# A change to a kernel

A Trainium2 kernel in raw Bass. Each change is traced through the code before it is run; then its result is given, and at the end why.

## The inputs

From the reference program:

~~~python
kernel_name = 'mk_sandwich_d2_jaxref_r8_5a8083'
~~~

The reference program's inputs, by name, type and shape:

~~~text
L0_attn_x: float32 [8, 512, 128]
L0_attn_norm_w: float32 [128]
L0_attn_v_w: float32 [128, 128]
L0_attn_v_b: float32 [128]
L0_attn_mx_w: float32 [512, 128]
L0_attn_mx_b: float32 [512]
L0_attn_h_w: float32 [128, 128]
L0_attn_h_b: float32 [128]
L0_attn_gamma: float32 [2, 128]
L0_attn_beta: float32 [2, 128]
L0_attn_alpha_rb: float32 [1, 128]
L0_attn_beta_rb: float32 [1, 128]
L0_attn_xproj_w: float32 [40, 128]
L0_attn_dt_w: float32 [128, 8]
L0_attn_dt_b: float32 [128]
L0_attn_A_log: float32 [128, 16]
L0_attn_D_p: float32 [128]
L0_ffn_w_gate: int32 [384, 128]
L0_ffn_w_up: int32 [384, 128]
L0_ffn_w_down: int32 [128, 384]
L1_attn_Wq: float32 [128, 128]
L1_attn_bq: float32 [128]
L1_attn_Wk: float32 [128, 128]
L1_attn_bk: float32 [128]
L1_attn_Wv: float32 [128, 128]
L1_attn_bv: float32 [128]
L1_attn_Wo: float32 [128, 128]
L1_attn_bo: float32 [128]
L1_attn_W_cross: float32 [16, 8, 8]
L1_attn_shift_weights: float32 [16, 4]
L1_attn_gate: float32 [16]
L1_ffn_wqkv: float32 [2, 128, 1536]
L1_ffn_q_scale: float32 [2, 64]
L1_ffn_k_scale: float32 [2, 64]
L1_ffn_wo: float32 [2, 512, 128]
L1_ffn_ln_g: float32 [2, 128]
L1_ffn_ln_b: float32 [2, 128]
L1_ffn_w1: float32 [2, 128, 682]
L1_ffn_b1: float32 [2, 682]
L1_ffn_w2: float32 [2, 341, 128]
L1_ffn_b2: float32 [2, 128]
~~~

## The kernel

This version passes the check below. Parts that the changes do not touch are left out, as marked.

~~~python
from contextlib import ExitStack
import math
import numpy as np
import concourse.bass as bass
from concourse import mybir
ALU = mybir.AluOpType
ACT = mybir.ActivationFunctionType
AX = mybir.AxisListType
F32 = mybir.dt.float32
BF16 = mybir.dt.bfloat16
I32 = mybir.dt.int32
U16 = mybir.dt.uint16
P = 128
BATCH, SEQ, DIM = 8, 512, 128
NJ = SEQ // P
STREAMS = 2
STATES = 16
# ... lines 18 to 20 left out
HEADS, HEAD_DIM = 16, 8
PAIRS = HEADS // 2
# ... lines 23 to 25 left out
DEPTH, LHEADS, LDIM, WINDOW = 2, 8, 64, 64
# ... lines 27 to 73 left out
class PsumRing:
# ... lines 75 to 80 left out
    def take(self, pe, name, freed_by):
        slot = self.n % self.slots
        self.n += 1
        for s, value in self.freed[slot]:
            pe.wait_ge(s, value)
        self.freed[slot] = freed_by
        self.where[name] = [slot, None]
        return self.psum[:, slot, :]
    def full(self, ins, name):
        self.groups += 1
        self.where[name][1] = self.groups
        ins.then_inc(self.done, 1)
    def read(self, eng, name):
        slot, value = self.where[name]
        eng.wait_ge(self.done, value)
        return self.psum[:, slot, :]
def build(nc, x_d, colp_d, rowp_d, wts_d, ints_d, cst_d, tab_d, bcst_d, ones_d, out_d, iterations=BATCH // STREAMS):
    ctx = ExitStack()
    with ctx:
        def sb(name, shape, dt=F32):
            return ctx.enter_context(nc.sbuf_tensor(name, shape, dt))
        sems = {}
        def sem(name):
            if name not in sems:
                sems[name] = ctx.enter_context(nc.semaphore(name))
            return sems[name]
        split_scratch = nc.dram_tensor("split_scratch", (STREAMS, 2, SPLITS, P, SEQ), BF16, kind="Internal").ap()
        max_scratch = nc.dram_tensor("max_scratch", (STREAMS, PARTS, HEADS, SEQ), BF16, kind="Internal").ap()
        colp = sb("colp", [P, NCOLS])
        rowp = sb("rowp", [P, NROWS])
        wts = sb("wts", [P, NWTS])
        cst = sb("cst", [P, NCST])
        bcst = sb("bcst", [P, NBCST], BF16)
# ... lines 114 to 120 stand in the diff
        mix = sb("mix", [P, P])
        stats = sb("stats", [P, STREAMS, NJ, 6])
        mv = sb("mv", [P, STREAMS, 8, NJ, 2])
        lnv = sb("lnv", [P, STREAMS, 8, NJ])
        rstd = sb("rstd", [P, STREAMS, 8, NJ])
        rms = sb("rms", [P, STREAMS, 6, NJ])
        small = sb("small", [P, 128])
        sm1 = sb("sm1", [P, STREAMS, 4, 4])
        neg_max = sb("neg_max", [P, STREAMS, NJ, HEADS])
# ... lines 130 to 136 stand in the diff
        lmax = sb("lmax", [P, 2, LHEADS])
        lsum = sb("lsum", [P, 2, LHEADS])
        psum = ctx.enter_context(nc.psum_tensor("psum", [P, 4, 1024], F32))
        long_acc = psum[:, 3, :]
        def col(name, i=0, rows=P):
            a = COLS[name][0] + i
            return colp[0:rows, a:a + 1]
        def row(name, i=0, w=128):
            a = ROWS[name][0] + i * w
            return rowp[:, a:a + w]
        def row4(name, i=0):
            return row(name, i).unsqueeze(1).to_broadcast([P, NJ, 128])
        def wt(name, a=0, w=128, rows=P):
# ... lines 150 to 156 left out
        def bconst(name, a=0, w=128, rows=P):
            a += BCST[name][0]
            return bcst[0:rows, a:a + w]
        def A(s, i, n=1):
            return arena[:, s, i:i + n, :].rearrange("p a n -> p (a n)")
        def blocks(ap, w=128):
            return ap.rearrange("p (j d) -> p j d", d=w)
        ident = const("ident")
# ... lines 165 to 167 left out
        with nc.Block() as block:
            @block.sync
            def _(sp):
# ... lines 171 to 174 left out
                sp.dma_start(rowp[:, :], rowp_d.to_broadcast([P, NROWS])).then_inc(loaded, 16)
                sp.dma_start(A(0, 0, 3)[:, 0:1152].bitcast(I32), ints_d).then_inc(loaded, 16)
                sp.dma_start(wts[:, :], wts_d).then_inc(loaded, 16)
                sp.dma_start(A(1, 0, 3), tab_d).then_inc(loaded, 16)
# ... lines 179 to 185 stand in the diff
                act.wait_ge(sem("params_loaded"), 112)
                nc.scalar.activation(small[:, 0:1], col("gate"), ACT.Sigmoid).then_inc(sem("param_funcs"), 1)
                nc.scalar.activation(small[:, 16:32], colp[:, COLS["A_log"][0]:COLS["A_log"][1]],
                                     ACT.Exp).then_inc(sem("param_funcs"), 1)
# ... lines 190 to 196 left out
            def _(dve):
                steps = [0]
                def step(ins):
                    steps[0] += 1
                    ins.then_inc(sem("param_step"), 1)
                    dve.wait_ge(sem("param_step"), steps[0])
# ... lines 203 to 205 left out
                nc.vector.scalar_tensor_tensor(out=A(0, 4)[:, 0:256], in0=table_in("cos0"), scalar=col("alpha"),
                                               in1=A(0, 6)[:, 0:256], op0=ALU.mult, op1=ALU.add).then_inc(sem("bias_operands"), 1)
                nc.vector.scalar_tensor_tensor(out=A(0, 5)[:, 0:256], in0=table_in("cos0"), scalar=col("beta_rb"),
                                               in1=A(0, 7)[:, 0:256], op0=ALU.mult, op1=ALU.add).then_inc(sem("bias_operands"), 1)
# ... lines 210 to 233 left out
                step(nc.vector.scalar_tensor_tensor(out=small[:, 48:56], in0=W, scalar=small[:, 1:2],
                                                    in1=small[:, 40:48], op0=ALU.mult, op1=ALU.add))
                step(nc.vector.tensor_tensor(blocks(mix[:, :], 8), blocks(const("blocks"), 8),
                                             small[:, 48:56].unsqueeze(1).to_broadcast([P, HEADS, 8]), ALU.mult))
                dve.wait_ge(sem("bias_products"), 1)
                step(nc.vector.tensor_copy(score_bias[:, :], psum[:, 0, 0:384]))
                for a in (0, 256):
                    step(nc.vector.tensor_tensor(score_bias[:, a:a + 128], score_bias[:, a:a + 128], const("causal"), ALU.add))
        x_v = x_d.rearrange("(i s) (j p) d -> i s p j d", s=STREAMS, p=P)
        out_v = out_d.rearrange("(i s) (j p) d -> i s p j d", s=STREAMS, p=P)
        layernorms = STREAMS
        units = [(s, j) for s in range(STREAMS) for j in range(NJ)]
# ... lines 246 to 262 stand in the diff
        sems.clear()
        body = nc.Block()
        with body as block:
            ring = PsumRing(psum, 3, sem("products"))
            @block.tensor
            def _(pe):
                take, full = ring.take, ring.full
                mm = nc.tensor.matmul
                def transposes(name, s, src, ready, freed):
                    pe.wait_ge(*ready)
                    ps = take(pe, (name, s), freed)
                    for j in range(NJ):
                        ins = nc.tensor.transpose(ps[:, j * 128:(j + 1) * 128], src[:, j * 128:(j + 1) * 128], ident)
                    full(ins, (name, s))
                for s in range(STREAMS):
                    transposes("xrT", s, A(s, XR), (sem("xr"), s + 1), [(sem("xrT"), s + 1)])
                for s in range(STREAMS):
                    pe.wait_ge(sem("xrT"), s + 1)
                    u = A(s, XRT)
                    ps = take(pe, ("bcdt", s), [(sem("bc_low"), s + 1), (sem("dt_low"), s + 1)])
                    mm(ps[0:96, 0:512], wt("bc_w", 0, 96), u, start=True, stop=True)
                    full(mm(ps[0:RANK, 512:1024], wt("dtl_w", 0, RANK), u, start=True, stop=True), ("bcdt", s))
                for s in range(STREAMS):
                    pe.wait_ge(sem("dt_low"), s + 1)
                    ps = take(pe, ("dt", s), [(sem("sp_z"), s + 1)])
                    full(mm(ps[:, 0:512], wt("dt_w", rows=RANK), A(s, DTLOW)[0:RANK, :], start=True, stop=True), ("dt", s))
                    ps = take(pe, ("v", s), [(sem("v_raw"), s + 1)])
                    for j in range(NJ):
# ... lines 291 to 310 stand in the diff
                    ps = take(pe, ("zr", s), [(sem("z"), s + 1), (sem("r"), s + 1)])
                    mm(ps[:, 0:512], wt("mx_w", 128), m, start=True, stop=True)
                    full(mm(ps[:, 512:1024], wt("mx_w", 256), m, start=True, stop=True), ("zr", s))
                    ps = take(pe, ("u", s), [(sem("u_raw"), s + 1)])
                    for j in range(NJ):
                        ins = mm(ps[:, j * 128:(j + 1) * 128], m[:, j * 128:(j + 1) * 128], wt("mx_w", 0), start=True, stop=True)
                    full(ins, ("u", s))
                for s in range(STREAMS):
                    pe.wait_ge(sem("qk_cols"), 2 * (s + 1))
                    ps = take(pe, ("scores", s), [(sem("scores_biased"), s + 1)])
# ... lines 321 to 327 left out
                for s in range(STREAMS):
                    pe.wait_ge(sem("probs"), s + 1)
                    ps = take(pe, ("probsT", s), [(sem("probsT"), s + 1)])
# ... lines 331 to 336 left out
                for s in range(STREAMS):
                    pe.wait_ge(sem("probsT"), s + 1)
                    pe.wait_ge(sem("v_rows"), s + 1)
                    ps = take(pe, ("av", s), [(sem("hr"), s + 1)])
                    v, pt = A(s, VAL), A(s, PROB_T, 2)
# ... lines 342 to 349 left out
                for s in range(STREAMS):
                    pe.wait_ge(sem("hr"), s + 1)
                    ps = take(pe, ("h", s), [(sem("h_raw"), s + 1)])
# ... lines 353 to 359 left out
                for s in range(STREAMS):
                    pe.wait_ge(sem("fxT"), s + 1)
                    for c in range(HIDDEN_CHUNKS):
                        ps = take(pe, ("gu", s, c), [(sem("fh"), s * 3 + c + 1)])
                        mm(ps[:, 0:512], ffw_gate[:, c, :], A(s, FXNT), start=True, stop=True)
                        full(mm(ps[:, 512:1024], ffw_up[:, c, :], A(s, FXNT), start=True, stop=True), ("gu", s, c))
                for s in range(STREAMS):
                    pe.wait_ge(sem("fh"), 3 * (s + 1))
                    ps = take(pe, ("down", s), [(sem("fo"), s + 1)])
# ... lines 369 to 373 left out
                for s in range(STREAMS):
                    transposes("axT", s, A(s, AXN), (sem("axn"), s + 1), [(sem("axT"), s + 1)])
                for s in range(STREAMS):
                    pe.wait_ge(sem("axT"), s + 1)
                    ps = take(pe, ("QK", s), [(sem("QT"), s + 1), (sem("k_parts"), s + 1)])
                    mm(ps[:, 0:512], wt("Wq"), A(s, AXNT), start=True, stop=True)
                    full(mm(ps[:, 512:1024], wt("Wk"), A(s, AXNT), start=True, stop=True), ("QK", s))
                    ps = take(pe, ("V", s), [(sem("v_ext"), s + 1)])
# ... lines 382 to 385 left out
                    pe.wait_ge(sem("QT"), s + 1)
                    ps = take(pe, ("QG", s), [(sem("q_parts"), s + 1)])
# ... lines 388 to 391 left out
                for s in range(STREAMS):
                    pe.wait_ge(sem(f"stacked{s}"), 16 * 6)
                    for j in range(NJ):
                        keys = (j + 1) * 128
                        for p in range(PAIRS):
                            i = (s * NJ + j) * PAIRS + p
                            ps = take(pe, ("s1", s, j, p), [(sem("row_max"), i + 1)])
                            for e in range(2):
                                mm(ps[:, e * 512:e * 512 + keys], stack(s, QSTK, e, STACK)[:, p, j * 128:keys],
                                   stack(s, KSTK, e, STACK)[:, p, 0:keys], start=True, stop=False)
                            for e in range(2):
                                ins = mm(ps[:, e * 512 + j * 128:e * 512 + keys], identb, bconst("causal"), start=False, stop=True)
                            full(ins, ("s1", s, j, p))
                for s in range(STREAMS):
                    pe.wait_ge(sem("nm_parts"), s + 1)
                    ps = take(pe, ("nmT", s), [(sem("nm_cols"), s + 1)])
                    for j in range(NJ):
                        ins = nc.tensor.transpose(ps.bitcast(BF16)[0:PARTS * HEADS, j * 128:(j + 1) * 128], nm_parts[:, s, j, :], identb)
# ... lines 410 to 430 stand in the diff
                            i = (s * PAIRS + p) * NJ + jk
                            ps = take(pe, ("s2", s, p, jk), [(sem("exps"), i + 1)])
                            for e in range(2):
                                mm(ps[:, e * 512:e * 512 + w], stack(s, KSTK, e, STACK + PARTS)[:, p, jk * 128:(jk + 1) * 128],
                                   stack(s, QSTK, e, STACK + PARTS)[:, p, jk * 128:SEQ], start=True, stop=False)
# ... lines 436 to 446 stand in the diff
                    for j in range(NJ):
                        ins = mm(ps[:, j * 128:(j + 1) * 128], A(s, AOT)[:, j * 128:(j + 1) * 128], wt("Wo"), start=True, stop=True)
                    full(ins, ("proj", s))
                for l in range(DEPTH):
# ... lines 451 to 456 left out
                    def qkv(u):
# ... lines 458 to 462 left out
                        ps = take(pe, ("lqk", l, u), [(sem("squares"), 2 * (lu + u + 1)), (sem("turned"), 2 * (lu + u + 1))])
                        mm(ps[:, 0:512], lhs, wts[:, wq:wq + 512], start=True, stop=True)
                        full(mm(ps[:, 512:1024], lhs, wts[:, wq + 512:wq + 1024], start=True, stop=True), ("lqk", l, u))
                        ps = take(pe, ("lv", l, u), [(sem("lv"), lu + u + 1)])
                        full(mm(ps[:, 0:512], lhs, wts[:, wq + 1024:wq + 1536], start=True, stop=True), ("lv", l, u))
                    def qk_transposes(u):
                        pe.wait_ge(sem("rotated"), 2 * (lu + u + 1))
                        ps = take(pe, ("lqkT", l, u), [(sem("lqT"), lu + u + 1), (sem("lkT"), lu + u + 1)])
# ... lines 471 to 476 left out
                    def window_scores(u):
# ... lines 478 to 480 left out
                        ps = take(pe, ("ls", l, u), [(sem("lexp"), lu + u + 1)])
# ... lines 482 to 499 left out
                    def prob_transposes(u):
                        pe.wait_ge(sem("lprobs"), lu + u + 1)
                        ps = take(pe, ("lpT", l, u), [(sem("lpT_a"), lu + u + 1), (sem("lpT_b"), lu + u + 1)])
# ... lines 503 to 506 left out
                    def window_values(u):
# ... lines 508 to 511 left out
                        ps = take(pe, ("lo", l, u), [(sem("lo"), lu + u + 1)])
                        pt = A(u % 2, LPT, 2)
# ... lines 514 to 522 left out
                    def window_project(u):
                        pe.wait_ge(sem("lo"), lu + u + 1)
                        ps = take(pe, ("lproj", l, u), [(sem("y1"), lu + u + 1)])
# ... lines 526 to 537 left out
                    for s in range(STREAMS):
                        pe.wait_ge(sem("shift2_a"), ls + s + 1)
                        pe.wait_ge(sem("shift2_b"), ls + s + 1)
                        ps = take(pe, ("mean", l, s), [(sem("centred"), ls + s + 1)])
                        full(mm(ps[:, 0:512], const("mean"), A(s, HT2), start=True, stop=True), ("mean", l, s))
                    for s in range(STREAMS):
                        pe.wait_ge(sem("centred_sq"), ls + s + 1)
                        ps = take(pe, ("var", l, s), [(sem("var_ln"), ls + s + 1)])
                        full(mm(ps[:, 0:512], const("mean"), A(s, SQF), start=True, stop=True), ("var", l, s))
                    for s in range(STREAMS):
                        pe.wait_ge(sem("hgb"), ls + s + 1)
                        for c in range(HIDDEN_CHUNKS):
                            m = HID_ROWS[c]
                            ps = take(pe, ("ag", l, s, c), [(sem("hh"), 3 * (ls + s) + c + 1)])
# ... lines 552 to 554 left out
                    for s in range(STREAMS):
                        pe.wait_ge(sem("hh"), 3 * (ls + s + 1))
                        ps = take(pe, ("w2", l, s), [(sem("y_raw"), ls + s + 1)])
# ... lines 558 to 564 left out
            def _(dve):
                steps = [0]
                def step(ins):
                    steps[0] += 1
                    ins.then_inc(sem("dve_step"), 1)
                def settle():
                    dve.wait_ge(sem("dve_step"), steps[0])
# ... lines 572 to 617 left out
                for s in range(STREAMS):
                    ps = ring.read(dve, ("dt", s))
                    ts(A(s, SPZ), ps[:, 0:512], col("dt_b"), None, ALU.add).then_inc(sem("sp_z"), 1)
                    ps = ring.read(dve, ("v", s))
                    tt(blocks(A(s, VB)), blocks(ps[:, 0:512]), row4("v_b"), ALU.add).then_inc(sem("v_raw"), 1)
                for s in range(STREAMS):
                    dve.wait_ge(sem("sp_exp"), s + 1)
                    ts(A(s, SPU), A(s, SPE), 1.0, None, ALU.add).then_inc(sem("sp_1pe"), 1)
# ... lines 626 to 634 left out
                    stt(out=A(s, DT), in0=A(s, SPZ), scalar=0.0, in1=A(s, SPL), op0=ALU.max, op1=ALU.add).then_inc(sem("dt"), 1)
                    dve.wait_ge(sem("dt"), s + 1)
                    tt(A(s, DTU), A(s, DT), A(s, XRT), ALU.mult).then_inc(sem("dtu"), 1)
                for s in range(STREAMS):
                    dve.wait_ge(sem("dtu"), s + 1)
                    def drive(n):
# ... lines 641 to 644 left out
                        tt(work[:, W_DBU + i % 2, :], A(s, DTU), ps[:, 0:512], ALU.mult).then_inc(sem("dbu"), 1)
                    drive(0)
                    for n in range(STATES):
                        i = s * STATES + n
                        dve.wait_ge(sem("da"), i + 1)
                        dve.wait_ge(sem("dbu"), i + 1)
                        if i >= 2:
                            dve.wait_ge(sem("hc"), i - 1)
                        nc.vector.tensor_tensor_scan(work[:, W_H + i % 2, :], work[:, W_DA + i % 3, :], work[:, W_DBU + i % 2, :],
                                                     0.0, ALU.mult, ALU.add).then_inc(sem("h"), 1)
# ... lines 655 to 665 stand in the diff
                    dve.wait_ge(sem("y_sig"), s + 1)
                    dve.wait_ge(sem("yd"), s + 1)
                    tt(A(s, MX), A(s, YD), A(s, YSIG), ALU.mult).then_inc(sem("mx"), 1)
                for s in range(STREAMS):
                    dve.wait_ge(sem("v_sig"), s + 1)
                    tt(A(s, VAL), A(s, VB), A(s, VSIG), ALU.mult).then_inc(sem("v_rows"), 1)
                for s in range(STREAMS):
                    ps = ring.read(dve, ("zr", s))
                    dve.wait_ge(sem("z_sig"), s + 1)
                    stt(out=A(s, ZF), in0=ps[:, 0:512], scalar=col("bz"), in1=A(s, ZSIG), op0=ALU.add,
# ... lines 676 to 679 left out
                    ts(A(s, QF), A(s, ZF), col("gamma0"), col("beta0"), ALU.mult, ALU.add).then_inc(sem("qk_cols"), 1)
                    ts(A(s, KF), A(s, ZF), col("gamma1"), col("beta1"), ALU.mult, ALU.add).then_inc(sem("qk_cols"), 1)
# ... lines 682 to 684 left out
                    tt(blocks(A(s, UB)), blocks(ps[:, 0:512]), row4("bu"), ALU.add).then_inc(sem("u_raw"), 1)
                for s in range(STREAMS):
                    ps = ring.read(dve, ("scores", s))
                    sbv = A(s, SB, 2)[:, 0:768].rearrange("p (c n) -> p c n", c=2)
                    tt(sbv, ps.rearrange("p (c n) -> p c n", c=2)[:, :, 0:384],
                       score_bias[:, :].unsqueeze(1).to_broadcast([P, 2, 384]), ALU.add).then_inc(sem("scores_biased"), 1)
# ... lines 691 to 708 left out
                for s in range(STREAMS):
                    ps = ring.read(dve, ("h", s))
                    tt(blocks(A(s, HB)), blocks(ps[:, 0:512]), row4("h_b"), ALU.add).then_inc(sem("h_raw"), 1)
# ... lines 712 to 751 left out
                for s in range(STREAMS):
                    ln_ready(4, s)
                    dve.wait_ge(sem("ln_var"), 4 * STREAMS + s + 1)
                    ln_apply(4, s, A(s, X2), A(s, AXN), None, sem("axn"))
                def parts(s, i):
                    return A(s, i, 2).bitcast(BF16).rearrange("p (c n) -> p c n", n=512)
                for s in range(STREAMS):
                    ps = ring.read(dve, ("QK", s))
                    kp = parts(s, KPARTS)
                    dve.wait_ge(sem("k_high"), s + 1)
                    stt(out=A(s, KRES), in0=ps[:, 512:1024], scalar=col("bk"), in1=kp[:, 0, :], op0=ALU.add,
                        op1=ALU.subtract).then_inc(sem("k_parts"), 1)
                    dve.wait_ge(sem("k_parts"), s + 1)
                    step(nc.vector.tensor_copy(kp[:, 1, :], A(s, KRES)))
# ... lines 766 to 773 stand in the diff
                    dve.wait_ge(sem("q_high"), s + 1)
                    tt(A(s, QRES), ps[:, 0:512], qp[:, 0, :], ALU.subtract).then_inc(sem("q_parts"), 1)
                    dve.wait_ge(sem("q_parts"), s + 1)
                    step(nc.vector.tensor_copy(qp[:, 1, :], A(s, QRES)))
                    settle()
                    tt(qp[:, 2, :], A(s, QRES), qp[:, 1, :], ALU.subtract).then_inc(sem("q_split"), 1)
                for s in range(STREAMS):
                    nm = neg_max[:, s, :, :].rearrange("p j (e a) -> p j e a", e=2)
                    for j in range(NJ):
                        for p in range(PAIRS):
# ... lines 784 to 786 left out
                    dve.wait_ge(sem("row_max"), NJ * PAIRS * (s + 1))
                    nmp = nm_parts[:, s, :, :].rearrange("p j (c h) -> p j c h", c=PARTS)
                    step(nc.vector.tensor_copy(nmp[:, :, 0, :], neg_max[:, s, :, :]))
                    settle()
                    step(tt(nm_res[:, s, :, :], neg_max[:, s, :, :], nmp[:, :, 0, :], ALU.subtract))
                    settle()
                    step(nc.vector.tensor_copy(nmp[:, :, 1, :], nm_res[:, s, :, :]))
# ... lines 794 to 808 stand in the diff
                    dve.wait_ge(sem("aout"), s + 1)
                    ln_stats(5, s, A(s, AOUT))
                for s in range(STREAMS):
                    sublayer_end(5, s, A(s, AOUT), X2, X3)
# ... lines 813 to 816 left out
                for l in range(DEPTH):
# ... lines 818 to 822 left out
                        nc.vector.tensor_copy(A(s, HT)[64:128, 1:512], ps[64:128, 0:511]).then_inc(sem("shift_b"), 1)
                    def rotate(u):
                        s, j = units[u]
                        ps = ring.read(dve, ("lqk", l, u))
# ... lines 827 to 833 stand in the diff
                            cos = tables[:, l, 2 * t, j, :].unsqueeze(1).to_broadcast([P, LHEADS, LDIM])
                            sin = tables[:, l, 2 * t + 1, j, :]
                            t1 = work[:, w + 2 + 2 * t, :].rearrange("p (h d) -> p h d", d=LDIM)
                            t2 = work[:, w + 3 + 2 * t, :].rearrange("p (h d) -> p h d", d=LDIM)
# ... lines 838 to 840 left out
                            tt(t2[:, :, 0:32], v[:, :, 32:64], sin[:, 0:32].unsqueeze(1).to_broadcast([P, LHEADS, 32]), ALU.mult)
                            ins = tt(t2[:, :, 32:64], v[:, :, 0:32], sin[:, 32:64].unsqueeze(1).to_broadcast([P, LHEADS, 32]), ALU.mult)
# ... lines 843 to 850 left out
                    def key_evac(u):
# ... lines 852 to 854 left out
                        nc.vector.tensor_copy(k[:, :, j * 128:(j + 1) * 128], blocks(ps[:, 512:1024])).then_inc(sem("lkT"), 1)
                    def maxima(u):
# ... lines 857 to 866 left out
                        nc.vector.reciprocal(lsum[:, b, :], lsum[:, b, :]).then_inc(sem("linv"), 1)
# ... lines 868 to 872 left out
                    def add_project(u):
# ... lines 874 to 876 left out
                        tt(A(s, Y1)[:, b], A(s, YA if l == 0 else YB)[:, b], ps[:, 0:128], ALU.add).then_inc(sem("y1"), 1)
# ... lines 878 to 891 left out
                    for s in range(STREAMS):
# ... lines 893 to 896 left out
                        ts(A(s, HGB), A(s, HNT), col("lg", l), col("lb", l), ALU.mult, ALU.add).then_inc(sem("hgb"), 1)
                    for s in range(STREAMS):
                        for c in range(HIDDEN_CHUNKS):
# ... lines 900 to 902 left out
                            stt(out=A(s, HH + c)[0:m, :], in0=ps[0:m, 0:512], scalar=col("b1a", 3 * l + c, m), in1=A(s, GG + c)[0:m, :],
                                op0=ALU.add, op1=ALU.mult).then_inc(sem("hh"), 1)
                    for s in range(STREAMS):
                        ps = ring.read(dve, ("w2", l, s))
                        y = A(s, YB if l == 0 else YA)
                        tt(blocks(y), blocks(ps[:, 0:512]), row4("b2", l), ALU.add).then_inc(sem("y_raw"), 1)
# ... lines 909 to 916 left out
                for s in range(STREAMS):
# ... lines 918 to 921 left out
                    tt(A(s, HT), A(s, X3), A(s, HN), ALU.add).then_inc(sem("out"), 1)
            @block.scalar
            def _(act):
                steps = [0]
                def step(ins):
                    steps[0] += 1
                    ins.then_inc(sem("act_step"), 1)
                def settle():
                    act.wait_ge(sem("act_step"), steps[0])
                fn = nc.scalar.activation
                table = nc.scalar.preload_act_table_set
                def ln_rstd(k, s):
# ... lines 934 to 936 left out
                    fn(rstd[:, s, k, :], lnv[:, s, k, :], ACT.Exp, scale=-0.5).then_inc(sem("ln_rstd"), 1)
# ... lines 938 to 940 left out
                for s in range(STREAMS):
# ... lines 942 to 944 left out
                    fn(rms[:, s, 3, :], rms[:, s, 2, :], ACT.Exp, scale=-0.5).then_inc(sem("rms"), 1)
# ... lines 946 to 952 left out
                for s in range(STREAMS):
# ... lines 954 to 956 left out
                    fn(A(s, SPE), A(s, SPE), ACT.Exp, scale=-1.0).then_inc(sem("sp_exp"), 1)
# ... lines 958 to 960 left out
                for s in range(STREAMS):
                    act.wait_ge(sem("dt"), s + 1)
                    for n_ in range(STATES):
# ... lines 964 to 966 left out
                        fn(work[:, W_DA + i % 3, :], A(s, DT), ACT.Exp, scale=col("A_log", n_)).then_inc(sem("da"), 1)
                table(SIGMOID)
                for s in range(STREAMS):
                    act.wait_ge(sem("yd"), s + 1)
# ... lines 971 to 1016 left out
                for s in range(STREAMS):
                    ps = ring.read(act, ("axT", s))
                    fn(A(s, AXNT), ps[:, 0:512], ACT.Copy).then_inc(sem("axT"), 1)
                for s in range(STREAMS):
                    ps = ring.read(act, ("QK", s))
                    fn(A(s, QT), ps[:, 0:512], ACT.Identity, bias=col("bq")).then_inc(sem("QT"), 1)
                    fn(A(s, KPARTS, 2).bitcast(BF16)[:, 0:512], ps[:, 512:1024], ACT.Identity, bias=col("bk")).then_inc(sem("k_high"), 1)
                    ps = ring.read(act, ("QG", s))
                    fn(A(s, QPARTS, 2).bitcast(BF16)[:, 0:512], ps[:, 0:512], ACT.Copy).then_inc(sem("q_high"), 1)
                for s in range(STREAMS):
                    ps = ring.read(act, ("nmT", s))
                    fn(nm_cols[:, s, :], ps.bitcast(BF16)[0:PARTS * HEADS, 0:512], ACT.Copy).then_inc(sem("nm_cols"), 1)
# ... lines 1029 to 1041 stand in the diff
                for k in (5, 6):
                    for s in range(STREAMS):
                        ln_rstd(k, s)
                for l in range(DEPTH):
# ... lines 1046 to 1050 left out
                    def squares(u):
# ... lines 1052 to 1056 left out
                        for t in (1, 0):
                            if t == 0:
                                act.wait_ge(sem("turned"), 2 * (lu + u) + 1)
                            fn(work[:, w + t, :], ps[:, t * 512:(t + 1) * 512], ACT.Square).then_inc(sem("squares"), 1)
# ... lines 1061 to 1068 left out
                        fn(invn[:, u % 4, :, :], lnss[:, u % 2, :, :], ACT.Exp, scale=-0.5).then_inc(sem("inv_norm"), 1)
                    def query_evac(u):
# ... lines 1071 to 1073 left out
                        fn(q[:, :, j * 128:(j + 1) * 128], blocks(ps[:, 0:512]), ACT.Copy).then_inc(sem("lqT"), 1)
                    def exps(u):
# ... lines 1076 to 1114 left out
                    for s in range(STREAMS):
# ... lines 1116 to 1118 left out
                        fn(A(s, RLN), A(s, RLN), ACT.Exp, scale=-0.5).then_inc(sem("var_rstd"), 1)
# ... lines 1120 to 1123 left out
                            ps = ring.read(act, ("ag", l, s, c))
                            fn(A(s, GG + c)[0:m, :], ps[0:m, 512:1024], ACT.Gelu, bias=col("b1g", 3 * l + c, m)).then_inc(sem("gelu"), 1)
                    table(LNEXP)
                for s in range(STREAMS):
# ... lines 1128 to 1133 stand in the diff
                        w = 8 * (u % 2)
                        pool.wait_ge(sem("turned"), 2 * (lu + u + 1))
                        if lu + u >= 2:
                            pool.wait_ge(sem("lkT"), lu + u - 1)
                            pool.wait_ge(sem("lqT"), lu + u - 1)
                        nc.gpsimd.tensor_tensor(work[:, w + 6, :], work[:, w + 2, :], work[:, w + 3, :],
                                                ALU.add).then_inc(sem("rotated"), 1)
                        nc.gpsimd.tensor_tensor(work[:, w + 4, :], work[:, w + 4, :], work[:, w + 5, :],
                                                ALU.add).then_inc(sem("k_sum"), 1)
                        pool.wait_ge(sem("k_sum"), lu + u + 1)
                        pool.wait_ge(sem("inv_norm"), lu + u + 1)
                        nc.gpsimd.tensor_tensor(work[:, w + 7, :].rearrange("p (h d) -> p h d", d=LDIM),
# ... lines 1146 to 1159 left out
            def _(sp):
                for s in range(STREAMS):
                    sp.dma_start(blocks(A(s, X0)), x_v[bass.ds(it, 1), s].rearrange("a p j d -> (a p) j d")).then_inc(sem(f"x_loaded{s}"), 16)
                for s in range(STREAMS):
# ... lines 1164 to 1169 left out
                    for t, dst in enumerate((QSTK, KSTK)):
                        st = A(s, dst, 4).bitcast(BF16).rearrange("p (a n) -> p a n", a=PAIRS)
                        for e in range(2):
                            sp.dma_start(st[e * 64:e * 64 + STACK],
                                         split_scratch[s, t].rearrange("c (f e a) n -> e (c f) a n", e=2, a=PAIRS)[e]).then_inc(sem(f"stacked{s}"), 16)
                            if t == 1:
                                sp.dma_start(st[e * 64 + STACK:e * 64 + STACK + PARTS].bitcast(U16), ones_d).then_inc(sem(f"stacked{s}"), 16)
                for s in range(STREAMS):
# ... lines 1178 to 1181 left out
                    for e in range(2):
                        sp.dma_start(st[e * 64 + STACK:e * 64 + STACK + PARTS], max_scratch[s, :, e * PAIRS:(e + 1) * PAIRS, :]).then_inc(sem(f"maxima_stacked{s}"), 16)
# ... lines 1184 to 1192 left out
                for s in range(STREAMS):
                    sp.wait_ge(sem("out"), s + 1)
                    sp.dma_start(out_v[bass.ds(it, 1), s].rearrange("a p j d -> (a p) j d"), blocks(A(s, HT))).then_inc(sem("stored"), 16)
                sp.wait_ge(sem("stored"), 16 * STREAMS)
        for handle in list(sems.values()):
# ... lines 1198 to 1200 left out
def pack(inp):
# ... lines 1202 to 1221 left out
    rows = {
# ... lines 1223 to 1241 left out
def constants():
# ... lines 1243 to 1262 left out
    rows = lambda v: v.reshape(NJ, P, LDIM).transpose(1, 0, 2).reshape(P, NJ * LDIM)
# ... lines 1264 to 1299 left out
~~~

## The check

Each version is built for the chip and then run in the instruction-level simulator with its race detector on. The run must end, and the outputs must be finite and agree with the reference within bounds. A version can fail by a data race, a semaphore race, a deadlock, NaN or inf, wrong values, a read of memory that it has not written, or a refusal by the build. The simulator fills memory that was never written with NaN and refuses most reads of bytes that still belong to an earlier tile. The race detector takes semaphore waits and drains, with what follows from them, as order. Queue order serves between TensorE's matmuls and transposes, except in the row-tile case below; on another engine it does not order a compute instruction's write after an earlier compute instruction's read, whatever the distance. It also counts as data races, when nothing orders them, two engines on one PSUM bank and 32-partition quadrant, reads included; two matmuls from different row tiles of one tiling mode into one bank and quadrant; and two Pool instructions in which different Q7 cores both read or both write the same 16 partitions, the cores being counted from each operand's start partition. A wait on an engine's compute instruction covers its earlier compute instructions. Most reads of SBUF or PSUM bytes last written under another tensor's name are refused, padding included.

## Change 1, to the kernel above

~~~diff
--- before.py
+++ after.py
@@ -114,7 +114,6 @@
         ffw = sb("ffw", [P, 9, 128])
         arena = sb("arena", [P, STREAMS, 24, SEQ])
         work = sb("work", [P, 16, SEQ])
-        v_ext = sb("v_ext", [P, STREAMS, NJ, HEADS, 9])
         v_prev = sb("v_prev", [P, 2, INNER])
         score_bias = sb("score_bias", [P, 384])
         tables = sb("tables", [P, DEPTH, 4, NJ, LDIM])
@@ -130,7 +129,7 @@
         nm_res = sb("nm_res", [P, STREAMS, NJ, HEADS])
         nm_parts = sb("nm_parts", [P, STREAMS, NJ, PARTS * HEADS], BF16)
         nm_cols = sb("nm_cols", [PARTS * HEADS, STREAMS, SEQ], BF16)
-        inv_sum = sb("inv_sum", [P, STREAMS, NJ, HEADS])
+        inv_sum = sb("inv_sum", [P, 2, NJ, 4])
         ssq = sb("ssq", [P, 2, 2, LHEADS])
         lnss = sb("lnss", [P, 2, 2, LHEADS])
         invn = sb("invn", [P, 4, 2, LHEADS])
@@ -179,7 +178,6 @@
                 sp.wait_ge(loaded, 112)
             @block.gpsimd
             def _(pool):
-                nc.gpsimd.memset(v_ext[:, :, :, :, 8:9], 1.0)
                 nc.gpsimd.memset(v_prev[:, :, :], 0.0)
             @block.scalar
             def _(act):
@@ -246,17 +244,23 @@
         def moves(l, u):
             s, j = units[u]
             return ((3, 4)[j % 2]) * (l * STREAMS + s) + (1, 2, 3, 4)[j]
+        def values_of(s):
+            return A(s, VE, 4).rearrange("p (j h d) -> p j h d", j=NJ, h=HEADS)
+        def probs_of(p, jk, e, a, b):
+            w = SEQ - jk * 128
+            at = (p % 3) * 2560 + (0, 1024, 1792, 2304)[jk] + e * w
+            return work[:, :, :].rearrange("p a n -> p (a n)")[:, at + a:at + b]
         X0, X1, X2, X3 = 0, 1, 0, 1
         XR, RES, XRT, VAL, DT, DTU = 1, 2, 3, 4, 5, 6
         SPZ, SPE, SPU, SPL, BCR, BCS, DTLOW, VB, VSIG = 7, 8, 9, 10, 11, 12, 13, 14, 15
         YD, YSIG, MX, ZSIG, RSIG, ZF, RF, QF, KF, UB, USIG, SB, PROB_T = 7, 8, 9, 10, 11, 12, 13, 14, 15, 16, 17, 18, 20
         HR, HB, HSIG, HO, HN = 5, 6, 10, 8, 22
         FXN, FXNT, FSIG, FG, FH, FO = 2, 3, 4, 7, 10, 13
-        AXN, AXNT, QT, QRES, KRES, QPARTS, KPARTS, QSTK, KSTK, AO, AOT, AOUT = 2, 3, 4, 5, 6, 7, 18, 10, 14, 4, 5, 6
+        AXN, AXNT, QT, QRES, KRES, QPARTS, KPARTS, QSTK, KSTK, AO, AOT, AOUT, OCOL, VE = 2, 3, 4, 5, 6, 7, 18, 10, 14, 4, 5, 6, 7, 20
         YA, Y1, YB, HT, LQT, LKT, LV = 2, 3, 23, 4, 6, 10, 14
         LP, LPT, LOT = 18, 20, 22
         HT2, CEN, SQF, RLN, HNT, HGB, GG, HH = 4, 5, 6, 7, 8, 9, 10, 13
-        W_DA, W_DBU, W_H, W_HC = 0, 3, 5, 7
+        W_DA, W_DBU, W_H, W_HC, W_SUM = 0, 3, 5, 7, 11
         loop = nc.Fori(0, iterations)
         it = ctx.enter_context(loop)
         sems_before = dict(sems)
@@ -291,20 +295,23 @@
                         ins = mm(ps[:, j * 128:(j + 1) * 128], A(s, XRT)[:, j * 128:(j + 1) * 128], wt("v_w"),
                                  start=True, stop=True)
                     full(ins, ("v", s))
+                def add_states(s, m):
+                    k = s * STATES // 2 + m
+                    pe.wait_ge(sem("pair_sum"), k + 1)
+                    mm(long_acc[:, s * 512:(s + 1) * 512], ident, work[:, W_SUM + k % 2, :],
+                       start=(m == 0), stop=(m == STATES // 2 - 1)).then_inc(sem("y_products"), 1)
                 for s in range(STREAMS):
                     pe.wait_ge(sem("bc_parts"), s + 1)
                     parts = A(s, BCS).bitcast(BF16)[0:96, 0:512]
-                    for n in range(STATES + 1):
+                    for n in range(STATES):
                         i = s * STATES + n
-                        if n < STATES:
-                            ps = take(pe, ("bc", s, n), [(sem("hc"), i + 1)])
-                            mm(ps[:, 0:512], bconst("select", n * 128, rows=96), parts, start=True, stop=True)
-                            full(mm(ps[:, 512:1024], bconst("select", (16 + n) * 128, rows=96), parts,
-                                    start=True, stop=True), ("bc", s, n))
-                        if n > 0:
-                            pe.wait_ge(sem("hc"), i)
-                            mm(long_acc[:, s * 512:(s + 1) * 512], ident, work[:, W_HC + (i - 1) % 2, :],
-                               start=(n == 1), stop=(n == STATES)).then_inc(sem("y_products"), 1)
+                        ps = take(pe, ("bc", s, n), [(sem("hc"), i + 1)])
+                        mm(ps[:, 0:512], bconst("select", n * 128, rows=96), parts, start=True, stop=True)
+                        full(mm(ps[:, 512:1024], bconst("select", (16 + n) * 128, rows=96), parts,
+                                start=True, stop=True), ("bc", s, n))
+                        if n % 2 == 1 and n >= 3:
+                            add_states(s, (n - 3) // 2)
+                    add_states(s, STATES // 2 - 1)
                 for s in range(STREAMS):
                     pe.wait_ge(sem("mx"), s + 1)
                     m = A(s, MX)
@@ -410,21 +417,27 @@
                     full(ins, ("nmT", s))
                 for s in range(STREAMS):
                     pe.wait_ge(sem(f"maxima_stacked{s}"), 32)
-                    if s > 0:
-                        pe.wait_ge(sem("ao"), s)
-                    else:
-                        pe.wait_ge(sem("yd"), STREAMS)
-                    def values(p):
-                        pe.wait_ge(sem("exps"), NJ * (s * PAIRS + p + 1))
-                        pt = work[:, 8 * (p % 2):8 * (p % 2) + 8, :].rearrange("p (k e) n -> p k e n", e=2)
-                        for e in range(2):
-                            h = e * PAIRS + p
-                            for j in range(NJ):
-                                o = (j // 2) * 512 + (j % 2) * 144 + h * 9
-                                for jk in range(j + 1):
-                                    ins = mm(long_acc[:, o:o + 9], pt[:, jk, e, (j - jk) * 128:(j - jk + 1) * 128],
-                                             v_ext[:, s, jk, h, :], start=(jk == 0), stop=(jk == j))
+                    def values(g):
+                        k = s * (HEADS // 4) + g
+                        pe.wait_ge(sem("exps"), NJ * (s * PAIRS + 2 * g + 2))
+                        if k >= 2:
+                            pe.wait_ge(sem("o_cols"), k - 1)
+                        else:
+                            pe.wait_ge(sem("yd"), STREAMS)
+                        acc = long_acc[:, (k % 2) * 512:(k % 2 + 1) * 512]
+                        for jk in range(NJ):
+                            for c in range(4):
+                                e, p = c // 2, 2 * g + c % 2
+                                ins = mm(acc[32 * c:32 * c + 32, jk * 128:512], values_of(s)[:, jk, e * PAIRS + p, :],
+                                         probs_of(s * PAIRS + p, jk, e, 0, SEQ - jk * 128), start=(jk == 0), stop=(jk == NJ - 1))
                         ins.then_inc(sem("value_products"), 1)
+                    def turn_values(g):
+                        k = s * (HEADS // 4) + g
+                        pe.wait_ge(sem("o_cols"), k + 1)
+                        ps = take(pe, ("oT", s, g), [(sem("ao_part"), k + 1)])
+                        for j in range(NJ):
+                            ins = nc.tensor.transpose(ps[:, j * 128:(j + 1) * 128], A(s, OCOL + k % 2)[:, j * 128:(j + 1) * 128], ident)
+                        full(ins, ("oT", s, g))
                     for p in range(PAIRS):
                         for jk in range(NJ):
                             w = SEQ - jk * 128
@@ -436,11 +449,14 @@
                             for e in range(2):
                                 ins = mm(ps[:, e * 512:e * 512 + 128], identb, bconst("causal_T"), start=False, stop=True)
                             full(ins, ("s2", s, p, jk))
-                        if p > 0:
-                            values(p - 1)
-                    values(PAIRS - 1)
-                for s in range(STREAMS):
-                    transposes("aoT", s, A(s, AO), (sem("ao"), s + 1), [(sem("aoT"), s + 1)])
+                        if p >= 2 and p % 2 == 0:
+                            values(p // 2 - 1)
+                        if p >= 3 and p % 2 == 1:
+                            turn_values((p - 3) // 2)
+                    values(HEADS // 4 - 1)
+                    turn_values(HEADS // 4 - 1)
+                for s in range(STREAMS):
+                    transposes("aoT", s, A(s, AO), (sem("ao_part"), HEADS // 4 * (s + 1)), [(sem("aoT"), s + 1)])
                 for s in range(STREAMS):
                     pe.wait_ge(sem("aoT"), s + 1)
                     ps = take(pe, ("proj", s), [(sem("aout"), s + 1)])
@@ -655,11 +671,11 @@
                         if n + 1 < STATES:
                             drive(n + 1)
                         ps = ring.read(dve, ("bc", s, n))
-                        if i >= 2:
-                            dve.wait_ge(sem("y_products"), i - 1)
+                        if i >= 4:
+                            dve.wait_ge(sem("pair_sum"), (i - 4) // 2 + 1)
                         dve.wait_ge(sem("h"), i + 1)
-                        tt(work[:, W_HC + i % 2, :], work[:, W_H + i % 2, :], ps[:, 512:1024], ALU.mult).then_inc(sem("hc"), 1)
-                    dve.wait_ge(sem("y_products"), STATES * (s + 1))
+                        tt(work[:, W_HC + i % 4, :], work[:, W_H + i % 2, :], ps[:, 512:1024], ALU.mult).then_inc(sem("hc"), 1)
+                    dve.wait_ge(sem("y_products"), STATES // 2 * (s + 1))
                     stt(out=A(s, YD), in0=A(s, XRT), scalar=col("D_p"), in1=long_acc[:, s * 512:(s + 1) * 512],
                         op0=ALU.mult, op1=ALU.add).then_inc(sem("yd"), 1)
                 for s in range(STREAMS):
@@ -766,8 +782,9 @@
                     settle()
                     tt(kp[:, 2, :], A(s, KRES), kp[:, 1, :], ALU.subtract).then_inc(sem("k_split"), 1)
                     ps = ring.read(dve, ("V", s))
+                    dve.wait_ge(sem("ve_ones"), s + 1)
                     for j in range(NJ):
-                        ins = tt(v_ext[:, s, j, :, 0:8], blocks(ps[:, j * 128:(j + 1) * 128], 8), blocks(row("bv"), 8), ALU.add)
+                        ins = tt(values_of(s)[:, j, :, 0:8], blocks(ps[:, j * 128:(j + 1) * 128], 8), blocks(row("bv"), 8), ALU.add)
                     ins.then_inc(sem("v_ext"), 1)
                     ps = ring.read(dve, ("QG", s))
                     qp = parts(s, QPARTS)
@@ -794,15 +811,28 @@
                     settle()
                     tt(nmp[:, :, 2, :], nm_res[:, s, :, :], nmp[:, :, 1, :], ALU.subtract).then_inc(sem("nm_parts"), 1)
                 for s in range(STREAMS):
-                    dve.wait_ge(sem("value_products"), PAIRS * (s + 1))
-                    o = long_acc.rearrange("p (b n) -> p b n", b=2)[:, :, 0:288].rearrange("p b (j h d) -> p b j h d", j=2, d=9)
-                    for b in range(2):
-                        step(nc.vector.reciprocal(inv_sum[:, s, 2 * b:2 * b + 2, :], o[:, b, :, :, 8]))
-                    settle()
-                    ao = A(s, AO).rearrange("p (j h d) -> p j h d", j=NJ, d=8)
-                    for j in range(NJ):
-                        ins = tt(ao[:, j, :, :], o[:, j // 2, j % 2, :, 0:8], inv_sum[:, s, j, :].unsqueeze(2).to_broadcast([P, HEADS, 8]), ALU.mult)
-                    ins.then_inc(sem("ao"), 1)
+                    def cols_evac(g):
+                        k = s * (HEADS // 4) + g
+                        dve.wait_ge(sem("value_products"), k + 1)
+                        if g >= 2:
+                            dve.wait_ge(sem("ao_part"), k - 1)
+                        nc.vector.tensor_copy(A(s, OCOL + k % 2), long_acc[:, (k % 2) * 512:(k % 2 + 1) * 512]).then_inc(sem("o_cols"), 1)
+                    def divide(g):
+                        k = s * (HEADS // 4) + g
+                        ps = ring.read(dve, ("oT", s, g))
+                        o = ps[:, 0:512].rearrange("p (j c d) -> p j c d", j=NJ, d=32)
+                        inv = inv_sum[:, k % 2, :, :]
+                        step(nc.vector.reciprocal(inv, o[:, :, :, 8]))
+                        settle()
+                        ao = A(s, AO).rearrange("p (j h d) -> p j h d", j=NJ, d=8)
+                        for e in range(2):
+                            h = e * PAIRS + 2 * g
+                            ins = tt(ao[:, :, h:h + 2, :], o[:, :, 2 * e:2 * e + 2, 0:8],
+                                     inv[:, :, 2 * e:2 * e + 2].unsqueeze(3).to_broadcast([P, NJ, 2, 8]), ALU.mult)
+                        ins.then_inc(sem("ao_part"), 1)
+                    for g in range(HEADS // 4):
+                        cols_evac(g)
+                        divide(g)
                 for s in range(STREAMS):
                     ps = ring.read(dve, ("proj", s))
                     tt(blocks(A(s, AOUT)), blocks(ps[:, 0:512]), row4("bo"), ALU.add).then_inc(sem("aout"), 1)
@@ -827,7 +857,7 @@
                         if lu + u >= 2:
                             dve.wait_ge(sem("rotated"), 2 * (lu + u - 1))
                         else:
-                            dve.wait_ge(sem("value_products"), PAIRS * STREAMS)
+                            dve.wait_ge(sem("value_products"), HEADS // 4 * STREAMS)
                         w = 8 * (u % 2)
                         for t in range(2):
                             v = ps[:, t * 512:(t + 1) * 512].rearrange("p (h d) -> p h d", d=LDIM)
@@ -1029,13 +1059,13 @@
                 for s in range(STREAMS):
                     for p in range(PAIRS):
                         i = s * PAIRS + p
-                        if i >= 2:
-                            act.wait_ge(sem("value_products"), i - 1)
-                        pt = work[:, 8 * (p % 2):8 * (p % 2) + 8, :].rearrange("p (k e) n -> p k e n", e=2)
+                        if i >= 3:
+                            act.wait_ge(sem("value_products"), (s * PAIRS + p - 3) // 2 + 1)
                         for jk in range(NJ):
                             ps = ring.read(act, ("s2", s, p, jk))
                             w = SEQ - jk * 128
-                            fn(pt[:, jk, :, 0:w], ps.rearrange("p (e n) -> p e n", e=2)[:, :, 0:w], ACT.Exp).then_inc(sem("exps"), 1)
+                            both = probs_of(i, jk, 0, 0, 2 * w).rearrange("p (e n) -> p e n", e=2)
+                            fn(both, ps.rearrange("p (e n) -> p e n", e=2)[:, :, 0:w], ACT.Exp).then_inc(sem("exps"), 1)
                 for s in range(STREAMS):
                     ps = ring.read(act, ("aoT", s))
                     fn(A(s, AOT), ps[:, 0:512], ACT.Copy).then_inc(sem("aoT"), 1)
@@ -1128,6 +1158,17 @@
                     ln_rstd(7, s)
             @block.gpsimd
             def _(pool):
+                for k in range(STREAMS * STATES // 2):
+                    pool.wait_ge(sem("hc"), 2 * k + 2)
+                    if k >= 2:
+                        pool.wait_ge(sem("y_products"), k - 1)
+                    nc.gpsimd.tensor_tensor(work[:, W_SUM + k % 2, :], work[:, W_HC + 2 * k % 4, :],
+                                            work[:, W_HC + (2 * k + 1) % 4, :], ALU.add).then_inc(sem("pair_sum"), 1)
+                for s in range(STREAMS):
+                    pool.wait_ge(sem("axn"), s + 1)
+                    nc.gpsimd.memset(A(s, VE, 4), 0.0).then_inc(sem("ve_zero"), 1)
+                    pool.wait_ge(sem("ve_zero"), s + 1)
+                    nc.gpsimd.memset(values_of(s)[:, :, :, 8:9], 1.0).then_inc(sem("ve_ones"), 1)
                 for l in range(DEPTH):
                     lu = l * len(units)
                     def combine(u):
~~~

### Trace

1. The hunks in diff order.
- Setup buffers: `v_ext` removed, `inv_sum` becomes [P,2,4,4], and the Pool memset of the ones column is removed from the setup block.
- Names: `values_of` is arena slots 20..23; `probs_of` packs `work`; `OCOL`=7, `VE`=20, `W_SUM`=11.
- PE scan: `add_states` reads `W_SUM`, waits `pair_sum`, and increments `y_products` 8 times per stream.
- PE values: groups of four heads go to 32-partition pieces of `long_acc`. `turn_values` takes ring entries `oT`, and `aoT` waits on `ao_part`.
- DVE scan: `W_HC` has four slots, guarded by `pair_sum`.
- DVE V: waits `ve_ones`, writes `values_of`.
- DVE end of attention: `cols_evac`, `divide`, semaphores `o_cols` and `ao_part`.
- `rotate`: the `value_products` target becomes 8.
- ACT: three probability slots and a new wait.
- Pool: pair sums, then two memsets per stream.

2. Pair sum indices. DVE writes `work[:, W_HC + i % 4, :]`, slots 7..10. Pool reads `W_HC + 2 * k % 4`, which parses as 7+((2k)%4): k=0 reads 7,8; k=1 reads 9,10; k=15 reads 9,10 for i=30,31 (30%4=2, 31%4=3). Its wait `hc` >= 2k+2 covers both. Slots 11,12 hold sums and do not overlap DA 0..2, DBU 3,4, H 5,6 or HC 7..10.

3. Is an HC slot overwritten while Pool reads it? i=4 waits `pair_sum` 1 (pair 0 held i=0,1); i=5 gives 1; i=6 gives 2; i=31 gives 14, that is k=13, which read i=26,27, and 27%4=3 is the slot written. Closed. Sum slot: k=2 waits `y_products` 1, which is the product of k=0; k=15 waits 14, which is k=13. Closed by `pool.wait_ge(sem("y_products"), k - 1)`.

4. Can the scan stall? PE emits bc 0..3, then `add_states(0)`, which needs `hc` 2; DVE reaches that from bc 0,1,2. DVE i=8 waits `pair_sum` 3, Pool k=2 waits `y_products` 1, issued after bc 3. At n=15 m=6 is issued, then m=7. DVE's `y_products` 8 and 16 match 8 products a stream. Bank s of `long_acc` is started at m=0 and stopped at m=7, while DVE reads the other stream's bank at most. The removed DVE wait on `y_products` guarded PE reads of HC, and PE no longer reads HC.

5. Value storage. `A(s, VE, 4)` is 4*512=2048 elements = 4*16*32, slots 20..23 of 24. Earlier printed users are PROB_T 20,21 and HN 22, with YB 23 only in the layers. Pool waits `axn`, an increment by DVE at sublayer 4. PROB_T is read by the PE `av` products, before `hr`, which the DVE chain to `axn` follows. HN's readers are in left-out lines; the printed names place them in sublayers before 4. KPARTS 18,19, QSTK 10..13 and KSTK 14..17 do not reach 20. Pool memset 0 is ordered before memset 1.0 by `ve_zero`.

6. Who writes all 32 columns before PE reads? Pool zeroes all, writes d=8 with 1.0, and DVE waits `ve_ones` s+1 and writes d=0..7. `values` prints no `v_ext` wait. The ring gives it: V's entry is freed by `v_ext` s+1, and the many `s1` takes reuse all three slots before any `s2`. Both counts are therefore waited on by PE. Closed by `self.freed[slot]` in `take`.

7. Probability packing. Widths 512, 384, 256, 128 doubled give starts 0, 1024, 1792, 2304 and end 2560; three give 7680 <= 8192. ACT's `both` covers both e pieces contiguously, with e at offset w, as PE reads them. ACT i=3 waits `value_products` 1 (pairs 0,1) and overwrites pair 0; i=4 waits 1, overwrites 1; i=5 waits 2; i=8 waits 3 and overwrites pair 5, held by group 2; i=15 waits 7 and overwrites pair 12, in group 6. All hold. The first three writes hit scan data, whose last Pool reads precede `pair_sum` 16, then PE, then the `s2` ring read.

8. Value matmuls. Stationary [128,32], moving [128,w], output partitions 32c..32c+31, columns jk*128..511: w = 512-128jk matches. Column starts 0/32/64/96 are the legal ones per the Trainium skill's TensorE page. At jk=0 each quadrant is started over all 512 columns. Does the start of c=1 clear c=0's bits? The skill's PSUM page makes the zero region the bank times only the written quadrants, so no. Later jk accumulate on set bits. Rows are all 128, so there is one row tile.

9. Bank reuse. Group k uses bank k%2; k=2 waits `o_cols` 1, k=7 waits 6. k=0,1 wait `yd` 2. DVE's read of bank k%2 happens only after `value_products` k+1, while PE may be in the other bank. Every element of the bank has been written, including zero rows 9..31.

10. OCOL. Slots 7,8 were QPARTS, whose DMA reads precede the `stacked` data in the left-out store waits. Within a stream, g=2 overwrites g=0's columns after `ao_part` k-1, which follows the `oT` read and so the transposes. g=0,1 of stream 1 use another arena half.

11. `inv_sum` write after read on DVE, which queue order does not cover. k=2 and 3 wait `ao_part` 1 and 2 in `cols_evac`. k=4 and 5 have g<2 and no such wait: a race with `divide(2)` or `divide(3)`? oT(2) and oT(3) are ring entries freed by `ao_part` 3 and 4. The next takes are s2(1,0,0), s2(1,0,1) and s2(1,0,2); the last two meet those slots and wait 3 and 4. `values` of k=4 comes later on PE, and DVE waits `value_products` 5. Ordered. k=6,7 wait 5,6.

12. Divide. Transposed column is 32c+d in block j; view (j c d) fits 512. c=2e+r holds head e*8+2g+r; DVE uses h=e*8+2g, columns 2e..2e+1. Sum at d=8. Operands are [P,4,2,8], three free dims, one of them in PSUM and one in SBUF. The skill's DVE operand page gives `tensor_tensor` three 3-D patterns, with partitions counted apart, so they fit. The reciprocal is settled before use.

13. Stall in the value phase? values(0) after s2 p=2, turn 0 after p=3, values(1) after p=4, turn 1 after p=5, values(2) after p=6 (needs `o_cols` 1), turn 2 after p=7, values(3) needs `o_cols` 2, then turn 3. ACT p=3 needs values 0, already issued; p=5 needs 2, issued after p=4; p=7 needs 3, issued after p=6. DVE alternates evac and divide, matching. `aoT` waits 4 and 8; `ao_part` totals 8.

14. Totals: `value_products` ends at 8, and `rotate` waits 8. Whether a left-out line (such as the start of ACT `squares`) still waits for an old count or `ao` cannot be seen. Space shrinks.

15. Forecast: no fault was found. The riskiest new access is the `inv_sum` reuse at k=4, closed by the ring's `ao_part` waits ahead of `value_products` 5. Remaining doubt is in left-out lines and in builder acceptance of output partition 96.

Verdict before the run: it passes the check (chance of passing: 84 in 100).

### Result

The version passed the check.

## Why change 1 passed

A near version deadlocked:

~~~text
DeadlockException: Deadlock detected!
simulate(): machine quiescent with 29 timeline(s) still parked — deadlock:
  core 0 I-3762: parked on SemWait { wait: SyncWait { sync_type: semaphore, id: 145, ant_name: Some("value_products"), wait_mode: sem_ge_imm, wait_value: Some(2), wait_reg: None }, receive_overhead_ns: 7 }
  core 0 I-4720: parked on SemWait { wait: SyncWait { sync_type: semaphore, id: 105, ant_name: Some("products"), wait_mode: sem_ge_imm, wait_value: Some(156), wait_reg: None }, receive_overhead_ns: 8 }
[cut]
~~~

From that version to this one:

~~~diff
--- before.py
+++ after.py
@@ -833,7 +833,5 @@
                     for g in range(HEADS // 4):
                         cols_evac(g)
-                        if g > 0:
-                            divide(g - 1)
-                    divide(HEADS // 4 - 1)
+                        divide(g)
                 for s in range(STREAMS):
                     ps = ring.read(dve, ("proj", s))
~~~

The easiest break was the order on the Vector queue between copying group g out and dividing it. On the Tensor queue `turn_values(0)` takes a ring slot for `oT`, freed only by `ao_part` 1, which `divide(0)` increments. The ring has three slots, so in the four `s2` takes of p = 4 the first two use the other slots and the third waits for `ao_part` 1. `values(1)` is issued only after those four.

The near version put `cols_evac(1)` before `divide(0)`. `cols_evac(1)` waits for `value_products` 2, which only `values(1)` can give. `values(1)` stood behind the third take, and that take stood behind `divide(0)`: a cycle. I-3762, parked on `value_products` 2, fits that Vector wait. I-4720, parked on `products` 156, is likely the Scalar engine waiting for an `s2` group that was never issued; the message names no engine.

Here `divide(g)` directly follows `cols_evac(g)`. `divide(0)` needs only `oT` of group 0, which the Tensor engine issues after p = 3 and which waits for `o_cols` 1 and, for its slot, for `exps` of an earlier `s2` group. So `ao_part` 1 depends on nothing issued after the take of p = 4 that waits for it.

The rule comes from the code: `take` waits for the slot's last readers, and each queue blocks at its first unmet wait. The deadlock message agrees.

The trace in hindsight. One clause of step 5 is false: it puts `HN`'s readers in left-out lines and in sublayers before 4, but the printed last line of the Vector block, `tt(A(s, HT), A(s, X3), A(s, HN), ALU.add)`, reads `HN` after the layers. That read comes after `VE` is done with slot 22, so the verdict stands. Step 13 decided it with "DVE alternates evac and divide, matching", which is true but brief: it checked the Scalar waits and `o_cols`, and did not follow the `oT` slot's `ao_part` wait into the `s2` takes of p = 4, where the near version stopped. Step 11 used that same ring wait, one stream later, to order `inv_sum`, and its counts 3 and 4 recount correctly. Step 15 named the `inv_sum` reuse as riskiest; the near run points to the order of copy and divide. Step 5 rested partly on left-out earlier uses of `HN`, and step 14 left open old waits in left-out lines; the pass settles both for this check, and also the build's acceptance of outputs starting at partition 96. The chip: not run.

To carry over. When a reader's evacuation and the follow-up that frees its ring slot are queued on one engine, count the producer's takes between them: no wait queued ahead of the freeing instruction may need work that the producer issues after the take that reuses the slot.
